# A change to a kernel

A Trainium2 kernel in raw Bass. Each change is traced through the code before it is run; then its result is given, and at the end why.

## The inputs

From the reference program:

~~~python
kernel_name = 'mk_xattn_ffn_d1_seqx_r4_f50d2b'
~~~

The reference program's inputs, by name, type and shape:

~~~text
x: float32 [8, 256, 512]
ctx_2048: float32 [8, 256, 512]
mask_Bx1x2048_fk1: float32 [8, 1, 512]
L0_xattn_Wq: float32 [256, 256]
L0_xattn_bq: float32 [256]
L0_xattn_Wk: float32 [256, 256]
L0_xattn_bk: float32 [256]
L0_xattn_Wv: float32 [256, 256]
L0_xattn_bv: float32 [256]
L0_ffn_gate_w: float32 [8, 512]
L0_ffn_w1: float32 [8, 704, 512]
L0_ffn_w2: float32 [8, 512, 352]
~~~

## The kernel

This version passes the check below. Parts that the changes do not touch are left out, as marked.

~~~python
from contextlib import ExitStack
import numpy as np
import concourse.bass as bass
from concourse import mybir
F32 = mybir.dt.float32
BF16 = mybir.dt.bfloat16
U32 = mybir.dt.uint32
I32 = mybir.dt.int32
ALU = mybir.AluOpType
ACT = mybir.ActivationFunctionType
X = mybir.AxisListType.X
B, C, T = 8, 256, 512
H, D = 16, 16
P = 128
UNITS = B * C // P
UH = P // D
NEG = 1.0e6
SCALE = 1.0 / float(np.sqrt(D))
EPS = 1e-5
E, I = 8, 352
# ... lines 21 to 26 left out
BIAS_ROW = D * len(PAIRS)
MAX_ROW = BIAS_ROW + 1
GROUP = 32
RAW_ROWS = BIAS_ROW + 1
ALL_ROWS = MAX_ROW + 3
# ... lines 32 to 34 left out
WRING = 3
ICHUNKS = [(0, 128), (128, 128), (256, 96)]
# ... lines 37 to 43 stand in the diff
    return 0 <= n < UNITS
def half(n):
    return n % 2
# ... lines 47 to 52 left out
class Count:
    def __init__(self, sem, events, step=1):
        self.sem, self.step, self.no = sem, step, {}
        if callable(events):
            events = [(n, name) for n in range(FIRST, LAST + 1) for name in events(n)]
        for event in events:
            self.no[event] = len(self.no) + 1
    def at(self, n, name, back=0):
        no = self.no.get((n, name))
        return None if no is None or no <= back else (no - back) * self.step
# ... lines 63 to 78 stand in the diff
        max_ = [(n, ("max", m)) for m in pairs_of(n, s)]
        ev += max_[:1]
        if s == 7 and has(n - 2):
            ev.append((n, "ranks"))
# ... lines 83 to 95 stand in the diff
    return [(s, j) for s in range(8) for j in range(4)] if has(n) else []
def build(nc, x, ctxt, mask, maskc, maskd, wq, wk, wv, bq, bk, bv, gate, w1, w2, ident, ut, iotas, out):
    top = ExitStack()
    with top:
        def dram(name, shape, dt):
            return nc.dram_tensor(name, shape, dt, kind="Internal").ap()
        stack_d = dram("stack_d", [2, 2, len(PAIRS), D, UH, T], BF16)
        mf_d = dram("mf_d", [2, T], F32)
        mrow_d = dram("mrow_d", [B, 2, 4, T], BF16)
        pv_d = dram("pv_d", [2, 2, 4, 32, T], F32)
        recip_d = dram("recip_d", [2, UH, T], F32)
# ... lines 107 to 111 left out
        idf = ksb("idf", [P, P], F32)
# ... lines 113 to 120 left out
        def load_expert(eng, e, chunk):
            at = (e % WRING) * WN
            if chunk < 4:
                o = at + chunk * 2 * I
                eng.dma_start(wring[:, o:o + 2 * I], w1[e, chunk * P:chunk * P + P, :]
# ... lines 126 to 135 left out
        experts(nc, load_expert, wring, weights_in, out, routed_d, idf, tab, ends, pairi)
def attention(nc, load_expert, x, ctxt, mask, maskc, maskd, wq, wk, wv, bq, bk, bv, gate, ident, ut, iotas,
              out, stack_d, mf_d, mrow_d, pv_d, recip_d, routed_d, idf, counts, io, tab, ends, pairi, pad):
    st = ExitStack()
    with st:
        def sb(name, shape, dt=F32):
            return st.enter_context(nc.sbuf_tensor(name, shape, dt))
        def sem(name):
            return st.enter_context(nc.semaphore(name))
        upper = sb("upper", [P, P], BF16)
# ... lines 146 to 161 left out
        qkf = sb("qkf", [P, 2, 2, T])
        rest = sb("rest", [P, 2, T])
        parts = sb("parts", [P, 2, 3, T], BF16)
        qk = [sb(f"qk{i}", [P, 2, UH, T], BF16) for i in range(2)]
        qs, ks = ([t[:, side] for t in qk] for side in range(2))
        vp = [sb(f"vp{i}", [P, 4, UH, 32]) for i in range(2)]
# ... lines 168 to 175 stand in the diff
        rb = sb("rb", [P, T])
        xr = sb("xr", [P, T])
# ... lines 178 to 191 left out
        utf = sb("utf", [P, P])
        before = sb("before", [P, E], BF16)
        first = sb("first", [1, E], BF16)
        junk = sb("junk", [P, 2, E])
        f = sb("f", [P, 6, E])
# ... lines 197 to 203 stand in the diff
        posf = sb("posf", [P, 2])
        pos = sb("pos", [P, 2, 2], U32)
        tiles = [st.enter_context(nc.psum_tensor(f"tile{i}", [P, 2, T], F32)) for i in range(NSLOT)]
        sc = [st.enter_context(nc.psum_tensor(f"sc{i}", [P, T], F32)) for i in range(NSC)]
        pvb = st.enter_context(nc.psum_tensor("pvb", [P, T], F32))
# ... lines 209 to 212 left out
        const_loaded = sem("const_loaded")
        const_made = sem("const_made")
        mask_made = sem("mask_made")
        mf_kept = sem("mf_kept")
        qf_in = sem("qf_in")
# ... lines 218 to 221 left out
        def of(ahead, *names):
            return lambda n: list(names) if has(n + ahead) else []
        ready = Count(sem("tile_ready"), TILES)
        drained = Count(sem("tile_drained"), [t for t in TILES if t[1] != "xT"])
        xt_out = Count(sem("xt_out"), of(-2, "xT"))
        scored = Count(sem("scored"), step_events)
        exped = Count(sem("exped"), step_events)
        pved = Count(sem("pved"), of(0, *range(8)))
        pv_out = Count(sem("pv_out"), of(0, 0, 1))
        pv_kept = [Count(sem(f"pv_kept{g}"), of(0, "g"), 16) for g in range(2)]
        x_in = [Count(sem(f"x_in{h}"), lambda n, h=h: ["x"] if has(n + 5) and half(n + 5) == h else [], 16)
                for h in range(2)]
        ctx_in = Count(sem("ctx_in"), lambda n: ["c"] if half(n) and has(n + 3) else [], 32)
        stats = Count(sem("stats"), of(5, "s", "a"))
        rstd = Count(sem("rstd"), of(5, "eps", "pow"))
        normed = Count(sem("normed"), of(5, "n"))
        split = [Count(sem(f"split{side}"), of(3 - side, 0, 1, 2, 3)) for side in range(2)]
# ... lines 239 to 246 stand in the diff
        post_in = Count(sem("post_in"), of(-1, "p"), 32)
        rb_in = Count(sem("rb_in"), of(-1, "rb"), 16)
        post = Count(sem("post"), of(-1, "mul", "x1"))
        x1_kept = Count(sem("x1_kept"), of(-2, "x"), 16)
        stats2 = Count(sem("stats2"), of(-2, "s", "a"))
        rstd2 = Count(sem("rstd2"), of(-2, "eps", "pow"))
        normed2 = Count(sem("normed2"), of(-2, 0, 1))
        choice = Count(sem("choice"), of(-2, "v8", "i8", "i8f", "sel", "selb"))
        gate_exp = Count(sem("gate_exp"), of(-2, "e"))
        place = Count(sem("place"), of(-2, "p0", "pos"))
        summed = Count(sem("summed"), of(-3, "s"))
        counted = sem("counted")
        weight = Count(sem("weight"), of(-3, "t", "ex1", "w0", "w1"))
        routed = Count(sem("routed"), of(-3, 0, 1), 16)
# ... lines 261 to 267 left out
        const = ((idf[:, :], ident),
                 (wv_s[:, :, :], wv.rearrange("(c p) o -> p c o", p=P)),
                 (bv_s[:, :], bv.rearrange("(o c) -> o c", o=1).broadcast_to([P, C])),
                 (mc[:, :, :], maskc),
                 (utf[:, :], ut),
                 (gate_s[:, :, :], gate.rearrange("(c p) e -> p c e", p=P)),
                 (md[:, :, :], maskd))
        CONST = 16 * len(const)
        MADE = 6
# ... lines 277 to 284 stand in the diff
                w = u + 3
                rows_ = slice(batch(w) * C, batch(w) * C + C)
                if (due := ready.at(u - 1, "v")) is not None:
                    sp.wait_ge(ready.sem, due)
                if (due := drained.at(u - 3, "k")) is not None:
                    sp.wait_ge(drained.sem, due)
                sp.dma_start(cin[:, parity(w)], ctxt[rows_, :].rearrange("(c p) t -> p c t", p=P)
                             ).then_inc(ctx_in.sem, 16)
                sp.dma_start(mb[:, parity(w), :], mask[batch(w):batch(w) + 1, :].broadcast_to([P, T])
                             ).then_inc(ctx_in.sem, 16)
            def load_x(u):
                w = u + 5
                if (due := normed.at(u - 2, "n")) is not None:
                    sp.wait_ge(normed.sem, due)
                sp.dma_start(xin[:, half(w), :], x[rows(w), :]).then_inc(x_in[half(w)].sem, 16)
            def stack(w, g):
                if (due := scored.at(w - 2, (4 * g + 3, 3))) is not None:
                    sp.wait_ge(scored.sem, due)
                heads = slice(4 * g, 4 * g + 4)
                sp.dma_start(qk[half(w)][0:BIAS_ROW, :, heads, :],
                             stack_d[half(w), :, :, :, heads, :].rearrange("s i d h t -> (i d) s h t")
                             ).then_inc(stacked[g].sem, 16)
                sp.dma_start(qk[half(w)][BIAS_ROW:BIAS_ROW + 1, :, heads, :],
                             mrow_d[batch(w):batch(w) + 1]).then_inc(stacked[g].sem, 16)
            def keep_split(u, side):
                w = u + 3 - side
                if (due := stacked[1].at(w - 3, "g")) is not None:
                    sp.wait_ge(stacked[1].sem, due)
                sp.wait_ge(split[side].sem, split[side].at(u, 3))
                for first, n, part in RUNS:
                    if side == 0:
                        src = parts[:, 0, part:part + 1, :].broadcast_to([P, n, T])
                    else:
                        src = parts[:, 1, 0:n, :]
                    sp.dma_start(stack_d[half(w), side, first:first + n].rearrange("i d h t -> (d h) i t"), src
                                 ).then_inc(split_kept[side].sem, 16)
            def store_product(u, g):
                sp.wait_ge(pv_out.sem, pv_out.at(u, g))
                if (due := den_in.at(u - 1, "d")) is not None:
                    sp.wait_ge(den_in.sem, due)
                if (due := post_in.at(u - 1, "p")) is not None:
# ... lines 326 to 332 left out
            def load_product(u):
# ... lines 334 to 337 left out
                if (due := rec_made.at(u - 1, "r")) is not None:
                    sp.wait_ge(rec_made.sem, due)
                sp.dma_start(den[:, :], product[:, D, :].rearrange("h (j t) -> h j t", t=32)
                              ).then_inc(den_in.sem, 16)
                if (due := post.at(u - 1, "x1")) is not None:
                    sp.wait_ge(post.sem, due)
                sp.dma_start(num[:, :], product[:, 0:D, :]).then_inc(post_in.sem, 16)
# ... lines 345 to 349 left out
            def load_recip(u):
                sp.wait_ge(rec_kept.sem, rec_kept.at(u, "k"))
                if (due := post.at(u - 1, "mul")) is not None:
# ... lines 353 to 365 stand in the diff
                if u and has(u + 1):
                    stack(u + 1, 1)
                if half(u) and has(u + 3):
                    load_ctx(u)
                if has(u + 5):
                    load_x(u)
                for n in (2 * u - 2, 2 * u - 1):
                    if 0 <= n < WRING * CHUNKS:
# ... lines 374 to 387 stand in the diff
                    sp.wait_ge(split_kept[0].sem, split_kept[0].at(u - 1, "k"))
                    sp.wait_ge(split_kept[1].sem, split_kept[1].at(u, "k"))
# ... lines 390 to 392 left out
                if has(u - 1):
                    load_recip(u)
# ... lines 395 to 401 stand in the diff
                                 ).then_inc(padded, 16)
                sp.dma_start(out[TOKENS:TOKENS + P, :], pad[:, 0:T]).then_inc(padded, 16)
            load_x(-5)
            load_x(-4)
            load_ctx(-3)
            sp.wait_ge(mask_made, 2)
            sp.dma_start(mf_d[:, :], mf[:, :, :]).then_inc(mf_kept, 16)
# ... lines 409 to 418 stand in the diff
                             ).then_inc(mrow_kept, 16)
            keep_split(-3, 0)
            keep_split(-2, 1)
# ... lines 422 to 424 left out
            sp.wait_ge(split_kept[1].sem, split_kept[1].at(-2, "k"))
            stack(0, 0)
# ... lines 427 to 441 stand in the diff
                    sp.wait_ge(const_made, MADE)
# ... lines 443 to 452 left out
        def _(pool):
            def ones_of(h):
                pool.memset(ks[h][96:128, :, :], 1.0).then_inc(ones_made, 1)
                pool.wait_ge(ones_made, 2 * h + 1)
                pool.memset(vp[h][:, :, :, D:], 1.0).then_inc(ones_made, 1)
                pool.wait_ge(ones_made, 2 * h + 2)
            def values_out(u):
                w = u + 1
                pool.wait_ge(const_loaded, CONST)
                pool.wait_ge(drained.sem, drained.at(u, "v"))
                if (due := pved.at(u - 1, 7)) is not None:
                    pool.wait_ge(pved.sem, due)
                pool.tensor_tensor(vp[half(w)][:, :, :, 0:D],
                                   vt[:, :, :].rearrange("p c (h d) -> p c h d", d=D),
                                   mc[:, batch(w), :].rearrange("p (c a b) -> p c a b", a=1, b=1)
                                   .broadcast_to([P, 4, UH, D]), ALU.mult).then_inc(vmade.sem, 1)
            def scatter(u):
                v = u - 3
                pool.wait_ge(const_made, MADE)
                pool.wait_ge(ready.sem, ready.at(u - 1, "ranks"))
                pool.tensor_tensor(before[:, :], before[:, :], selb[:, :], ALU.add).then_inc(summed.sem, 1)
                pool.tensor_copy(xa[:, half(v), :, T + 1:T + 2],
                                 io[:, 80 + v:81 + v].rearrange("p (a o) -> p a o", a=1)
                                 .broadcast_to([P, 2, 1])).then_inc(weight.sem, 1)
# ... lines 477 to 493 left out
            def batch_rstd(u):
                at = ln[:, half(u + 5), :]
                pool.wait_ge(stats.sem, stats.at(u, "a"))
                pool.tensor_scalar(at[:, 9:10], at[:, 7:8], EPS, None, ALU.add).then_inc(rstd.sem, 1)
                pool.wait_ge(rstd.sem, rstd.at(u, "eps"))
                pool.tensor_tensor(at[:, 8:9], at[:, 9:10], io[:, 1:2], ALU.pow).then_inc(rstd.sem, 1)
# ... lines 500 to 504 left out
            def part(u, side):
                w = u + 3 - side
                src = qkf[:, half(w), side, :]
                done = split[side]
                at = u - side
                pool.wait_ge(drained.sem, drained.at(at, "qk"[side]))
                if (due := split_kept[side].at(u - 1, "k")) is not None:
# ... lines 512 to 522 left out
            def residual(u):
# ... lines 524 to 528 left out
                if (due := x1_kept.at(u - 1, "x")) is not None:
                    pool.wait_ge(x1_kept.sem, due)
                if (due := normed2.at(u - 1, 1)) is not None:
# ... lines 532 to 535 left out
            batch_rstd(-5)
            batch_rstd(-4)
# ... lines 538 to 553 stand in the diff
                    values_out(u)
                if has(u - 3):
                    scatter(u)
                if has(u + 5):
                    batch_rstd(u)
                if has(u + 3):
                    part(u, 0)
# ... lines 561 to 564 left out
        def _(act):
            def product_out(u, g):
                act.wait_ge(pved.sem, pved.at(u, 4 * g + 3))
                if (due := pv_kept[g].at(u - 1, "g")) is not None:
                    act.wait_ge(pv_kept[g].sem, due)
                nc.scalar.activation(ov[:, g, :], pvb[:, :], ACT.Copy).then_inc(pv_out.sem, 1)
            def transposed_out(u):
                act.wait_ge(ready.sem, ready.at(u, "xT"))
                if (due := drained.at(u - 1, "logits")) is not None:
                    act.wait_ge(drained.sem, due)
                nc.scalar.activation(xt[:, :, :], tiles[TILE_NO[u, "xT"] % NSLOT][:, 0, :]
                                     .rearrange("p (c o) -> p c o", c=4), ACT.Copy).then_inc(xt_out.sem, 1)
            def gate_weight(u):
                act.wait_ge(choice.sem, choice.at(u, "v8"))
                if (due := weight.at(u, "w1")) is not None:
# ... lines 580 to 582 left out
            def unit(u):
                for s in range(8):
                    for j in range(4):
                        if has(u):
                            act.wait_ge(scored.sem, scored.at(u, (s, j)))
                            if j == 0 and (due := pved.at(u, s, back=2)) is not None:
                                act.wait_ge(pved.sem, due)
                            nc.scalar.activation(pr[s % 2][:, j, :], sc[(32 * u + 4 * s + j) % NSC][:, :],
# ... lines 591 to 599 left out
            for dst, src, loaded in early:
# ... lines 601 to 607 stand in the diff
        @block.vector
        def _(dve):
            def batch_stats(u, step):
                w = u + 5
                if not has(w):
                    return
                at = ln[:, half(w), :]
                if step == 0:
                    dve.wait_ge(x_in[half(w)].sem, x_in[half(w)].at(u, "x"))
                    if (due := normed.at(u - 2, "n")) is not None:
                        dve.wait_ge(normed.sem, due)
                    dve.bn_stats(at[:, 0:6], xin[:, half(w), :]).then_inc(stats.sem, 1)
                if step == 1:
                    dve.wait_ge(stats.sem, stats.at(u, "s"))
                    dve.bn_aggr(at[:, 6:8], at[:, 0:6]).then_inc(stats.sem, 1)
            def normalize(u):
                w = u + 5
                if not has(w):
                    return
                at = ln[:, half(w), :]
                dve.wait_ge(rstd.sem, rstd.at(u, "pow"))
                if (due := ready.at(w - 7 + half(w + 1), "q")) is not None:
                    dve.wait_ge(ready.sem, due)
                dve.tensor_scalar(xh[:, parity(w), half(w), :], xin[:, half(w), :], at[:, 6:7], at[:, 8:9],
                                  ALU.subtract, ALU.mult).then_inc(normed.sem, 1)
            def token_normalize(u, j):
                v = u - 2
                if not has(v):
                    return
                dve.wait_ge(rstd2.sem, rstd2.at(u, "pow"))
                if j == 0 and (due := routed.at(u - 1, 1)) is not None:
                    dve.wait_ge(routed.sem, due)
                dve.tensor_scalar(xa[:, half(v), j, 0:T], x1[:, half(v), :], l2[:, 6:7], l2[:, 8:9],
                                  ALU.subtract, ALU.mult).then_inc(normed2.sem, 1)
            def token_stats(u, step):
                v = u - 2
                if not has(v):
                    return
                if step == 0:
                    dve.wait_ge(post.sem, post.at(u - 1, "x1"))
                    if (due := normed2.at(u - 1, 1)) is not None:
                        dve.wait_ge(normed2.sem, due)
                    dve.bn_stats(l2[:, 0:6], x1[:, half(v), :]).then_inc(stats2.sem, 1)
                if step == 1:
                    dve.wait_ge(stats2.sem, stats2.at(u, "s"))
                    dve.bn_aggr(l2[:, 6:8], l2[:, 0:6]).then_inc(stats2.sem, 1)
            def reciprocals(u, step):
# ... lines 655 to 659 left out
                if step == 1:
                    dve.wait_ge(rec_made.sem, rec_made.at(u, "r"))
                    if (due := rec_kept.at(u - 1, "k")) is not None:
# ... lines 663 to 665 left out
            def tile_of(u, name):
                dve.wait_ge(ready.sem, ready.at(u, name))
                return tiles[TILE_NO[u, name] % NSLOT]
            def maximum(u, j):
# ... lines 670 to 696 stand in the diff
                    return
                if step == 0:
                    dve.tensor_copy(lg[:, :], tile_of(u, "logits")[:, 0, 0:E]).then_inc(drained.sem, 1)
                if step == 1:
                    dve.wait_ge(drained.sem, drained.at(u, "logits"))
                    if (due := gate_exp.at(u - 1, "e")) is not None:
# ... lines 703 to 710 left out
                if step == 4:
                    dve.wait_ge(choice.sem, choice.at(u, "i8f"))
                    dve.tensor_tensor(sel[:, :, :], io[:, 8:16].rearrange("p (a e) -> p a e", a=1)
                                      .broadcast_to([P, 2, E]),
                                      i8f[:, 0:2].rearrange("p (j o) -> p j o", o=1).broadcast_to([P, 2, E]),
                                      ALU.is_equal).then_inc(choice.sem, 1)
                if step == 5:
                    dve.wait_ge(choice.sem, choice.at(u, "sel"))
                    if (due := summed.at(u, "s")) is not None:
                        dve.wait_ge(summed.sem, due)
                    dve.tensor_tensor(selb[:, :], sel[:, 0, :], sel[:, 1, :], ALU.add).then_inc(choice.sem, 1)
            def rows_of(u, step):
# ... lines 723 to 725 left out
                if step == 0:
                    t = tile_of(u, "ranks")
                    for j in range(2):
                        dve.scalar_tensor_tensor(out=junk[:, j, :], in0=sel[:, j, :], scalar=1.0,
                                                 in1=t[:, 0, 0:E], op0=ALU.mult, op1=ALU.mult,
                                                 accum_out=posf[:, j:j + 1]
                                                 ).then_inc((place, drained)[j].sem, 1)
                if step == 1:
                    dve.wait_ge(place.sem, place.at(u, "p0"))
                    dve.wait_ge(drained.sem, drained.at(u, "ranks"))
                    if (due := routed.at(u - 1, 1)) is not None:
                        dve.wait_ge(routed.sem, due)
                    dve.tensor_copy(pos[:, half(v), :], posf[:, :]).then_inc(place.sem, 1)
            def projection_out(u, side):
                w = u + 3
                if not has(w):
                    return
                t = tile_of(u, "qk"[side])
                dve.wait_ge(ctx_in.sem, ctx_in.at(w - 3 - half(w), "c"))
                if (due := split[side].at(u - 2 + side, 1)) is not None:
                    dve.wait_ge(split[side].sem, due)
                dve.scalar_tensor_tensor(
                    out=qkf[:, half(w), side, :], in0=t[:, 0, :],
                    scalar=bqk[:, side, half(w):half(w) + 1], in1=mb[:, parity(w), :],
                    op0=ALU.add, op1=ALU.mult).then_inc(drained.sem, 1)
            def values_out(u):
                w = u + 1
                if not has(w):
                    return
                t = tile_of(u, "v")
                if (due := vmade.at(u - 1, "v")) is not None:
                    dve.wait_ge(vmade.sem, due)
                dve.tensor_tensor(vt[:, :, :], t[:, 0, :].rearrange("p (c o) -> p c o", c=4),
# ... lines 759 to 803 stand in the diff
                at_ = [0]
# ... lines 805 to 820 left out
                num_n = io[0:1, 32:32 + NT].rearrange("p (n o) -> p n o", o=1).broadcast_to(nt_e)
# ... lines 822 to 825 left out
                do(dve.tensor_tensor(g0, g2, f[0:1, CUM:CUM + 1, :].broadcast_to(nt_e), ALU.is_ge))
                do(dve.tensor_tensor(g1, g0, f[0:1, SEG:SEG + 1, :].broadcast_to(nt_e), ALU.mult))
# ... lines 828 to 844 left out
            def key_parts(u):
                w = u + 2
                src = qkf[:, half(w), 1, :]
                dve.wait_ge(drained.sem, drained.at(u - 1, "k"))
# ... lines 849 to 858 left out
            dve.memset(pad[:, 0:T + 1], 0.0).then_inc(const_made, 1)
            dve.memset(ones[:, :], 1.0).then_inc(const_made, 1)
            dve.memset(before[:, :], 0.0).then_inc(const_made, 1)
            for u in (-5, -4):
                batch_stats(u, 0)
                batch_stats(u, 1)
            normalize(-5)
            normalize(-4)
            dve.wait_ge(io_in, 16)
            dve.tensor_copy(first[:, :], io[0:1, 16:24]).then_inc(const_made, 1)
            dve.tensor_scalar(pad[:, T + 1:T + 2], io[:, 0:1], float(TOKENS), None, ALU.add
                              ).then_inc(const_made, 1)
# ... lines 871 to 875 left out
            projection_out(-3, 0)
            dve.wait_ge(wk_in, 32)
            projection_out(-3, 1)
            dve.tensor_copy(mrow[:, 0, :], mall[:, :]).then_inc(mask_made, 1)
            dve.tensor_scalar(mrow[:, 1, :], mall[:, :], 1.0, NEG / SCALE, ALU.subtract, ALU.mult
                              ).then_inc(mask_made, 1)
# ... lines 882 to 910 stand in the diff
            dve.tensor_copy(counts[:, :], tiles[0][:, 0, 0:E]).then_inc(counted, 1)
# ... lines 912 to 914 left out
        def _(pe):
            def slot(u, name):
                i = TILE_NO[u, name]
                if i >= NSLOT:
                    last = TILES[i - NSLOT]
                    if last[1] == "xT":
                        pe.wait_ge(xt_out.sem, xt_out.at(*last))
                    else:
                        pe.wait_ge(drained.sem, drained.at(*last))
                return tiles[i % NSLOT]
            def scores(u, s, j):
                g, c = s // 4, s % 4
                h = 4 * g + j
# ... lines 928 to 934 stand in the diff
                                 ks[half(u)][0:ALL_ROWS, h, c * P:c * P + P],
                                 qs[half(u)][0:ALL_ROWS, h, :], start=True, stop=True
                                 ).then_inc(scored.sem, 1)
# ... lines 938 to 944 stand in the diff
                    last = nc.tensor.matmul(t[:, i, :], qs[half(w)][0:RAW_ROWS, h, c * P:c * P + P],
                                            ks[half(w)][0:RAW_ROWS, h, :], start=True, stop=True)
# ... lines 947 to 958 stand in the diff
                if s == 0:
                    pe.wait_ge(vmade.sem, vmade.at(u - 1, "v"))
                    if (due := pv_out.at(u - 1, 1)) is not None:
# ... lines 962 to 965 left out
                for i in range(4):
                    last = nc.tensor.matmul(pvb[32 * i:32 * i + 32, :], vp[half(u)][:, c, 4 * g + i, :],
                                            pr[s % 2][:, i, :], start=(c == 0), stop=(c == 3))
                last.then_inc(pved.sem, 1)
            def project(u, side):
                w = u + 3
                if not has(w):
                    return
                t = slot(u, "qk"[side])
                if side == 0:
                    pe.wait_ge(normed.sem, normed.at(w - 4 - half(w), "n"))
                else:
                    pe.wait_ge(ctx_in.sem, ctx_in.at(w - 3 - half(w), "c"))
                weight, source = ((wq_s, xh), (wk_s, cin))[side]
                for c in range(2):
                    last = nc.tensor.matmul(t[:, 0, :], weight[:, c, half(w) * P:half(w) * P + P],
                                            source[:, parity(w), c, :], start=(c == 0), stop=(c == 1))
                last.then_inc(ready.sem, 1)
            def values(u):
                w = u + 1
                if not has(w):
                    return
                t = slot(u, "v")
                for s in range(4):
                    for c in range(2):
                        last = nc.tensor.matmul(t[:, 0, s * P:s * P + P],
                                                cin[:, parity(w), c, s * P:s * P + P],
                                                wv_s[:, c, half(w) * P:half(w) * P + P],
                                                start=(c == 0), stop=(c == 1))
                last.then_inc(ready.sem, 1)
            def transpose_tokens(u):
# ... lines 997 to 999 left out
                t = slot(u, "xT")
                for c in range(4):
                    last = nc.tensor.transpose(t[:, 0, c * P:c * P + P],
                                               xa[:, half(u), 0, c * P:c * P + P], idf[:, :])
                last.then_inc(ready.sem, 1)
            def logits(u):
# ... lines 1006 to 1008 left out
                t = slot(u, "logits")
                for c in range(4):
                    last = nc.tensor.matmul(t[:, 0, 0:E], xt[:, c, :], gate_s[:, c, :],
                                            start=(c == 0), stop=(c == 3))
                last.then_inc(ready.sem, 1)
            def ranks(u):
# ... lines 1015 to 1017 left out
                t = slot(u, "ranks")
                if (due := summed.at(u, "s")) is not None:
                    pe.wait_ge(summed.sem, due)
                nc.tensor.matmul(t[:, 0, 0:E], ones[0:1, :], first[:, :], start=True, stop=False)
# ... lines 1022 to 1033 stand in the diff
                    if has(u):
                        scores(u, s, 0)
                        scores(u, s, 1)
                    for m in todo[:1]:
                        raw_scores(u, m)
# ... lines 1039 to 1045 left out
                    if s == 7:
                        ranks(u)
# ... lines 1048 to 1056 stand in the diff
                        project(u, 0)
                    if s == 4:
                        transpose_tokens(u)
# ... lines 1060 to 1066 stand in the diff
            project(-3, 0)
            pe.wait_ge(wk_in, 32)
# ... lines 1069 to 1088 stand in the diff
            pe.wait_ge(drained.sem, drained.total())
            nc.tensor.matmul(tiles[0][:, 0, 0:E], ones[:, :], before[:, :], start=True, stop=True).then_inc(counted, 1)
def experts(nc, load_expert, wring, weights_in, out, routed_d, idf, tab, ends, pairi):
    st = ExitStack()
    with st:
        def sb(name, shape, dt=F32):
            return st.enter_context(nc.sbuf_tensor(name, shape, dt))
        def sem(name):
            return st.enter_context(nc.semaphore(name))
# ... lines 1098 to 1101 left out
        at = sb("at", [P, len(ICHUNKS), P])
# ... lines 1103 to 1149 left out
        def _(dve):
# ... lines 1151 to 1195 left out
            last = last_tile(dve)
# ... lines 1197 to 1232 left out
        def _(pe):
            count = pairs(pe)
            def transpose_rows(n, k):
# ... lines 1236 to 1238 left out
                for c in range(4):
                    last = nc.tensor.transpose(xtp[:, c * P:c * P + P], xl[:, k, c * P:c * P + P], idf[:, :])
                last.then_inc(xt_ready, 1)
            def project(k, off, dst, o, done):
                for c in range(4):
                    last = nc.tensor.matmul(dst[:, 0:I], xt[k][:, c, :],
                                            wring[:, bass.ds(off + (c * 2 * I + o), I)],
                                            start=(c == 0), stop=(c == 3))
                last.then_inc(done, 1)
# ... lines 1248 to 1256 left out
            def transpose_act(n, k):
# ... lines 1258 to 1260 left out
                for c, (o, w) in enumerate(ICHUNKS):
                    last = nc.tensor.transpose(atp[0:w, c * P:c * P + P], ac[:, k, o:o + w], idf[:, :])
                last.then_inc(at_ready, 1)
            def down(n, k):
# ... lines 1265 to 1268 left out
                for c, (o, w) in enumerate(ICHUNKS):
                    last = nc.tensor.matmul(dp[:, :], at[0:w, c, :], wring[0:w, bass.ds(off + (W1N + c * T), T)],
                                            start=(c == 0), stop=(c == len(ICHUNKS) - 1))
                last.then_inc(down_done, 1)
# ... lines 1273 to 1284 left out
            last = last_tile(pe)
# ... lines 1286 to 1325 left out
~~~

## The check

Each version is built for the chip and then run in the instruction-level simulator with its race detector on. The run must end, and the outputs must be finite and agree with the reference within bounds. A version can fail by a data race, a semaphore race, a deadlock, NaN or inf, wrong values, a read of memory that it has not written, or a refusal by the build. The simulator fills memory that was never written with NaN and refuses most reads of bytes that still belong to an earlier tile. The race detector takes semaphore waits and drains, with what follows from them, as order. Queue order serves between TensorE's matmuls and transposes, except in the row-tile case below; on another engine it does not order a compute instruction's write after an earlier compute instruction's read, whatever the distance. It also counts as data races, when nothing orders them, two engines on one PSUM bank and 32-partition quadrant, reads included; two matmuls from different row tiles of one tiling mode into one bank and quadrant; and two Pool instructions in which different Q7 cores both read or both write the same 16 partitions, the cores being counted from each operand's start partition. A wait on an engine's compute instruction covers its earlier compute instructions. Most reads of SBUF or PSUM bytes last written under another tensor's name are refused, padding included.

## Change 1, to the kernel above

~~~diff
--- before.py
+++ after.py
@@ -37,7 +37,7 @@
 FIRST, LAST = -5, UNITS + 2
 CHUNKS = 6
 NPAIR = 16
-LEAD = 4
+LAG = 4
 NSLOT = 2
 NSC = 3
 def has(n):
@@ -63,16 +63,16 @@
     def total(self):
         return self.step * len(self.no)
 def pairs_of(n, s):
-    first = LEAD + 2 * s
-    if first < NPAIR:
-        return [first, first + 1] if has(n + 1) else []
-    return [first - NPAIR, first - NPAIR + 1] if has(n + 2) else []
+    first = 2 * s - LAG
+    if first < 0:
+        return [first + NPAIR, first + NPAIR + 1] if has(n) else []
+    return [first, first + 1] if has(n + 1) else []
 def unit_of(n, m):
-    return n + 1 if m >= LEAD else n + 2
+    return n if m >= NPAIR - LAG else n + 1
 def fillers(n, s):
     return ((["v"] if s == 1 and has(n + 1) else []) + (["q"] if s == 3 and has(n + 3) else [])
             + (["xT"] if s == 4 and has(n - 2) else []) + (["logits"] if s == 5 and has(n - 2) else [])
-            + (["maxT"] if s == 6 and has(n + 1) else []) + (["k"] if s == 7 and has(n + 3) else []))
+            + ([("maxT", 1)] if s == 2 and has(n) else []) + ([("maxT", 0)] if s == 6 and has(n + 1) else []) + (["k"] if s == 7 and has(n + 3) else []))
 def tile_events(n):
     ev = []
     for s in range(8):
@@ -83,13 +83,12 @@
         ev += max_[1:]
         ev += [(n, name) for name in fillers(n, s)]
         if n == 0 and s == 0:
+            ev.append((-1, "k"))
+        if n == 0 and s == 2:
             ev.append((-1, "q"))
-        if n == 0 and s == 2:
-            ev.append((-1, "k"))
     return ev
-FIRST_TILES = ([(-3, "q"), (-3, "k"), (-2, "q"), (-2, "k")] + [(-2, ("max", m)) for m in range(LEAD)]
-               + [(-1, ("max", m)) for m in range(LEAD, NPAIR)] + [(-1, "maxT"), (-1, ("max", 0)), (-1, ("max", 1)),
-               (-1, "v"), (-1, ("max", 2)), (-1, ("max", 3))])
+FIRST_TILES = ([(-3, "q"), (-3, "k"), (-2, "q"), (-2, "k")] + [(-1, ("max", m)) for m in range(8)]
+               + [(-1, "v"), (-1, ("maxT", 0))] + [(-1, ("max", m)) for m in range(8, NPAIR - LAG)])
 TILES = FIRST_TILES + [tile for n in range(LAST + 1) for tile in tile_events(n)]
 TILE_NO = {tile: i for i, tile in enumerate(TILES)}
 def step_events(n):
@@ -168,8 +167,8 @@
         pr = [sb(f"pr{i}", [P, 4, T]) for i in range(2)]
         ov = sb("ov", [P, 2, T])
         mx = sb("mx", [P, 2, 32])
-        mxr = sb("mxr", [32, P])
-        mxt = sb("mxt", [32, 3, P], BF16)
+        mxr = sb("mxr", [16, P])
+        mxt = sb("mxt", [16, 3, P], BF16)
         den = sb("den", [P, 32])
         rec = sb("rec", [P, 2, 32])
         num = sb("num", [P, T])
@@ -197,7 +196,7 @@
         fi = sb("fi", [P, 2, E], I32)
         padrow = sb("padrow", [1, E], I32)
         ge = sb("ge", [1, 3, NT * E])
-        qf = pr[0][:, :, :].rearrange("p (g s) t -> p g s t", g=2)
+        qf = pr[0][:, 0:2, :]
         mf = ge[:, :, :].rearrange("o a b -> o (a b)")[:, 0:2 * T].rearrange("o (s t) -> o s t", s=2)
         tf = sb("tf", [1, 8, NT])
         pairf = sb("pairf", [1, 2])
@@ -239,8 +238,8 @@
         split_kept = [Count(sem(f"split_kept{side}"), of(3 - side, "k"), 3 * 16) for side in range(2)]
         stacked = [Count(sem(f"stacked{g}"), of(2 - g, "g"), 32) for g in range(2)]
         vmade = Count(sem("vmade"), of(1, "v"))
-        maxsplit = Count(sem("maxsplit"), of(1, "p0", "p1", "p2"))
-        maxrows = Count(sem("maxrows"), of(1, "m"), 48)
+        maxsplit = Count(sem("maxsplit"), lambda n: [(g, i) for g in (1, 0) if has(n + 1 - g) for i in range(3)])
+        maxrows = Count(sem("maxrows"), lambda n: [g for g in (1, 0) if has(n + 1 - g)], 48)
         den_in = Count(sem("den_in"), of(-1, "d"), 16)
         rec_made = Count(sem("rec_made"), of(-1, "r", "m"))
         rec_kept = Count(sem("rec_kept"), of(-1, "k"), 16)
@@ -277,8 +276,8 @@
         def heads_in(eng, heads):
             eng.wait_ge(drained.sem, drained.at(-3, "k"))
             for h in heads:
-                at = GROUP * (h % 4)
-                eng.dma_start(qf[at:at + D, h // 4, :, :], qkf[h::UH, 0, :, :]).then_inc(qf_in, 16)
+                at = GROUP * h
+                eng.dma_start(qf[at:at + D, :, :], qkf[h::UH, 0, :, :]).then_inc(qf_in, 16)
         @block.sync
         def _(sp):
             def load_ctx(u):
@@ -353,13 +352,13 @@
                     sp.wait_ge(post.sem, due)
                 sp.dma_start(rb[:, :], recip_d[half(u - 1)].rearrange("h (o t) -> h o t", o=1)
                               .broadcast_to([UH, D, T])).then_inc(rb_in.sem, 16)
-            def keep_maxima(u):
-                w = u + 1
-                sp.wait_ge(maxsplit.sem, maxsplit.at(u, "p2"))
-                if (due := scored.at(u - 1, (7, 3))) is not None:
+            def keep_maxima(u, g):
+                w = u + 1 - g
+                sp.wait_ge(maxsplit.sem, maxsplit.at(u, (g, 2)))
+                if (due := scored.at(w - 2, (4 * g + 3, 3))) is not None:
                     sp.wait_ge(scored.sem, due)
                 for i in range(3):
-                    sp.dma_start(qs[half(w)][MAX_ROW + i:MAX_ROW + i + 1, :, :]
+                    sp.dma_start(qs[half(w)][MAX_ROW + i:MAX_ROW + i + 1, 4 * g:4 * g + 4, :]
                                  .rearrange("o h (c t) -> o (h c) t", t=P), mxt[:, i, :]
                                  ).then_inc(maxrows.sem, 16)
             def unit(u):
@@ -374,14 +373,17 @@
                         load_expert(sp, n // CHUNKS, n % CHUNKS)
                 if has(u - 1):
                     store_product(u - 1, 1)
-                if u == 0:
-                    keep_split(-1, 0)
                 if has(u + 2):
                     keep_split(u, 1)
+                if u == 0:
+                    keep_maxima(0, 1)
+                    keep_split(-1, 0)
                 if has(u - 1):
                     load_product(u)
                 if has(u - 2):
                     store_x1(u)
+                if u and has(u):
+                    keep_maxima(u, 1)
                 if has(u - 1):
                     store_recip(u)
                 if has(u + 2):
@@ -395,7 +397,7 @@
                 if has(u + 3):
                     keep_split(u, 0)
                 if has(u + 1):
-                    keep_maxima(u)
+                    keep_maxima(u, 0)
             def pads():
                 for i in range(4):
                     sp.dma_start(routed_d[E * CAP + i * P:E * CAP + (i + 1) * P, :], pad[:, :]
@@ -409,10 +411,9 @@
             load_x(-3)
             load_x(-2)
             sp.wait_ge(mf_kept, 16)
-            for g in range(2):
-                sp.dma_start(qf[D::GROUP, g, :, :], mf_d.rearrange("(o s) t -> o s t", o=1).broadcast_to([4, 2, T])
-                             ).then_inc(qf_in, 16)
-            heads_in(sp, range(4))
+            sp.dma_start(qf[D::GROUP, :, :], mf_d.rearrange("(o s) t -> o s t", o=1).broadcast_to([4, 2, T])
+                         ).then_inc(qf_in, 16)
+            heads_in(sp, range(2))
             sp.wait_ge(mask_made, 4)
             for side in range(2):
                 sp.dma_start(mrow_d[:, side], mrow[:, side:side + 1, :].broadcast_to([B, 4, T])
@@ -427,15 +428,15 @@
             stack(0, 1)
             keep_split(-2, 0)
             load_ctx(-1)
-            load_x(-1)
             keep_split(-1, 1)
+            keep_maxima(-1, 0)
             sp.wait_ge(ones_made, 3)
             sp.wait_ge(split_kept[0].sem, split_kept[0].at(-2, "k"))
             sp.wait_ge(split_kept[1].sem, split_kept[1].at(-1, "k"))
             for g in range(2):
                 sp.wait_ge(stacked[g].sem, stacked[g].at(g - 2, "g"))
                 stack(1, g)
-            keep_maxima(-1)
+            load_x(-1)
             for u in range(LAST + 1):
                 unit(u)
                 if u == 1:
@@ -538,16 +539,17 @@
             pool.wait_ge(normed.sem, normed.at(-4, "n"))
             ones_of(1)
             part(-3, 0)
-            batch_rstd(-3)
-            batch_rstd(-2)
             part(-2, 0)
             part(-1, 1)
             values_out(-1)
-            batch_rstd(-1)
-            part(-1, 0)
+            batch_rstd(-3)
+            batch_rstd(-2)
             for u in range(LAST + 1):
                 if has(u + 2):
                     part(u, 1)
+                if u == 0:
+                    part(-1, 0)
+                    batch_rstd(-1)
                 if has(u - 2):
                     token_rstd(u)
                 if has(u + 1):
@@ -601,7 +603,7 @@
                 act.dma_start(dst, src).then_inc(loaded, 16)
             for dst, src in const:
                 act.dma_start(dst, src).then_inc(const_loaded, 16)
-            heads_in(act, range(4, 8))
+            heads_in(act, range(2, 4))
             act.wait_ge(const_made, MADE)
             for u in range(FIRST, LAST + 1):
                 unit(u)
@@ -670,27 +672,28 @@
                 w = unit_of(u, j)
                 if not has(w):
                     return
-                if j == 0 and (due := ready.at(u - 1, "maxT")) is not None:
+                if j == 0 and (due := ready.at(u - 1, ("maxT", 1))) is not None:
                     dve.wait_ge(ready.sem, due)
                 t = tile_of(u, ("max", j))
                 cols = mx[:, half(w), 2 * j:2 * j + 2]
-                if w == 0:
-                    at = 4 * (4 * (j // 8) + 2 - 2 * (j % 2)) + j % 8 // 2
+                if w == 0 and j < 8:
+                    at = 4 * (2 - 2 * (j % 2)) + j // 2
                     cols = mx[:, 0, at:at + 5:4]
                 dve.tensor_reduce(cols, t[:, :, :], X, ALU.max, negate=True
                                   ).then_inc(drained.sem, 1)
-            def split_maxima(u):
-                if not has(u + 1):
-                    return
-                t = tile_of(u, "maxT")[0:32, 0, 0:P]
-                if (due := maxrows.at(u - 1, "m")) is not None:
+            def split_maxima(u, g):
+                w = u + 1 - g
+                if not has(w):
+                    return
+                t = tile_of(u, ("maxT", g))[0:16, 0, 0:P]
+                if (due := maxrows.at(u - 1 + g, 1 - g)) is not None:
                     dve.wait_ge(maxrows.sem, due)
                 dve.tensor_copy(mxt[:, 0, :], t).then_inc(maxsplit.sem, 1)
-                dve.wait_ge(maxsplit.sem, maxsplit.at(u, "p0"))
+                dve.wait_ge(maxsplit.sem, maxsplit.at(u, (g, 0)))
                 dve.tensor_tensor(mxr[:, :], t, mxt[:, 0, :], ALU.subtract).then_inc(drained.sem, 1)
-                dve.wait_ge(drained.sem, drained.at(u, "maxT"))
+                dve.wait_ge(drained.sem, drained.at(u, ("maxT", g)))
                 dve.tensor_copy(mxt[:, 1, :], mxr[:, :]).then_inc(maxsplit.sem, 1)
-                dve.wait_ge(maxsplit.sem, maxsplit.at(u, "p1"))
+                dve.wait_ge(maxsplit.sem, maxsplit.at(u, (g, 1)))
                 dve.tensor_tensor(mxt[:, 2, :], mxr[:, :], mxt[:, 1, :], ALU.subtract).then_inc(maxsplit.sem, 1)
             def choose(u, step):
                 if not has(u - 2):
@@ -759,45 +762,49 @@
                                   bv_s[:, half(w) * P:half(w) * P + P].rearrange("p (a o) -> p a o", a=1)
                                   .broadcast_to([P, 4, P]), ALU.add).then_inc(drained.sem, 1)
             def unit(u):
-                maximum(u, 4)
-                maximum(u, 5)
+                maximum(u, 12)
+                maximum(u, 13)
+                if u == 0:
+                    projection_out(-1, 1)
+                    batch_stats(-1, 0)
+                    batch_stats(-1, 1)
+                maximum(u, 14)
+                token_stats(u, 0)
+                maximum(u, 15)
+                token_stats(u, 1)
+                values_out(u)
+                maximum(u, 0)
+                token_normalize(u, 0)
+                maximum(u, 1)
+                token_normalize(u, 1)
+                split_maxima(u, 1)
                 if u == 0:
                     projection_out(-1, 0)
-                maximum(u, 6)
-                token_stats(u, 0)
-                maximum(u, 7)
-                token_stats(u, 1)
-                values_out(u)
-                maximum(u, 8)
-                token_normalize(u, 0)
-                maximum(u, 9)
-                token_normalize(u, 1)
-                if u == 0:
-                    projection_out(-1, 1)
-                maximum(u, 10)
+                    normalize(-1)
+                maximum(u, 2)
                 batch_stats(u, 0)
                 reciprocals(u, 0)
-                maximum(u, 11)
+                maximum(u, 3)
                 batch_stats(u, 1)
                 reciprocals(u, 1)
                 projection_out(u, 0)
-                maximum(u, 12)
-                maximum(u, 13)
-                maximum(u, 14)
+                maximum(u, 4)
+                maximum(u, 5)
+                maximum(u, 6)
                 normalize(u)
-                maximum(u, 15)
+                maximum(u, 7)
                 choose(u, 0)
                 choose(u, 1)
                 choose(u, 2)
                 choose(u, 3)
-                maximum(u, 0)
+                maximum(u, 8)
                 choose(u, 4)
-                maximum(u, 1)
+                maximum(u, 9)
                 choose(u, 5)
-                split_maxima(u)
-                maximum(u, 2)
+                split_maxima(u, 0)
+                maximum(u, 10)
                 rows_of(u, 0)
-                maximum(u, 3)
+                maximum(u, 11)
                 rows_of(u, 1)
                 projection_out(u, 1)
             def plan_tiles():
@@ -882,29 +889,22 @@
             key_parts(-2)
             projection_out(-2, 0)
             projection_out(-2, 1)
-            for j in range(LEAD):
-                maximum(-2, j)
+            for j in range(4):
+                maximum(-1, j)
+            dve.wait_ge(const_loaded, CONST)
+            dve.tensor_copy(upper[:, :], utf[:, :]).then_inc(const_made, 1)
+            dve.wait_ge(const_made, MADE)
+            for j in range(4, 8):
+                maximum(-1, j)
+            values_out(-1)
+            split_maxima(-1, 0)
+            for j in range(8, NPAIR - LAG):
+                maximum(-1, j)
             for u in (-3, -2):
                 batch_stats(u, 0)
                 batch_stats(u, 1)
-            dve.wait_ge(const_loaded, CONST)
-            dve.tensor_copy(upper[:, :], utf[:, :]).then_inc(const_made, 1)
-            dve.wait_ge(const_made, MADE)
-            for j in range(LEAD, 8):
-                maximum(-1, j)
             normalize(-3)
             normalize(-2)
-            for j in range(8, NPAIR):
-                maximum(-1, j)
-            split_maxima(-1)
-            maximum(-1, 0)
-            maximum(-1, 1)
-            values_out(-1)
-            maximum(-1, 2)
-            maximum(-1, 3)
-            batch_stats(-1, 0)
-            batch_stats(-1, 1)
-            normalize(-1)
             for u in range(LAST + 1):
                 unit(u)
             dve.wait_ge(counted, 1)
@@ -928,7 +928,9 @@
                 if u == 0 and c == 0 and j == 0:
                     pe.wait_ge(stacked[g].sem, stacked[g].at(g - 2, "g"))
                 if s == 0 and j == 0:
-                    pe.wait_ge(maxrows.sem, maxrows.at(u - 1, "m"))
+                    pe.wait_ge(maxrows.sem, maxrows.at(u - 1, 0))
+                if s == 4 and j == 0:
+                    pe.wait_ge(maxrows.sem, maxrows.at(u, 1))
                 if (due := exped.at(u, (s, j), back=NSC)) is not None:
                     pe.wait_ge(exped.sem, due)
                 nc.tensor.matmul(sc[(32 * u + 4 * s + j) % NSC][:, :],
@@ -938,7 +940,7 @@
             def raw_scores(u, m):
                 w = unit_of(u, m)
                 if m % 8 == 0:
-                    pe.wait_ge(stacked[m // 8].sem, stacked[m // 8].at(u, "g"))
+                    pe.wait_ge(stacked[m // 8].sem, stacked[m // 8].at(w - 2 + m // 8, "g"))
                 t = slot(u, ("max", m))
                 for i in range(2):
                     h, c = (2 * m + i) // 4, (2 * m + i) % 4
@@ -947,12 +949,11 @@
                 last.then_inc(ready.sem, 1)
             def first_raw(u, m):
                 t = slot(u, ("max", m))
-                g, c, j = m // 8, m % 8 // 2, 2 - 2 * (m % 2)
+                c, j = m // 2, 2 - 2 * (m % 2)
                 for i in range(2):
                     at = GROUP * (j + i)
-                    both = qf[at:at + D + 1, g, :, :]
-                    last = nc.tensor.matmul(t[:, i, :], both[:, 0, c * P:c * P + P], both[:, 1, :],
-                                            start=True, stop=True)
+                    last = nc.tensor.matmul(t[:, i, :], qf[at:at + D + 1, 0, c * P:c * P + P],
+                                            qf[at:at + D + 1, 1, :], start=True, stop=True)
                 last.then_inc(ready.sem, 1)
             def product(u, s):
                 g, c = s // 4, s % 4
@@ -1022,12 +1023,14 @@
                 nc.tensor.matmul(t[:, 0, 0:E], upper[:, :], selb[:, :], start=False, stop=False)
                 nc.tensor.matmul(t[:, 0, 0:E], ones[:, :], before[:, :], start=False, stop=True
                                  ).then_inc(ready.sem, 1)
-            def transpose_maxima(u):
-                if not has(u + 1):
-                    return
-                pe.wait_ge(drained.sem, drained.at(u, ("max", NPAIR - 1)))
-                t = slot(u, "maxT")
-                nc.tensor.transpose(t[0:32, 0, 0:P], mx[:, half(u + 1), :], idf[:, :]).then_inc(ready.sem, 1)
+            def transpose_maxima(u, g):
+                w = u + 1 - g
+                if not has(w):
+                    return
+                pe.wait_ge(drained.sem, drained.at(u, ("max", 8 * g + 7)))
+                t = slot(u, ("maxT", g))
+                nc.tensor.transpose(t[0:16, 0, 0:P], mx[:, half(w), 16 * g:16 * g + 16], idf[:, :]
+                                    ).then_inc(ready.sem, 1)
             def unit(u):
                 for s in range(8):
                     todo = pairs_of(u, s)
@@ -1048,9 +1051,11 @@
                     for m in todo[1:]:
                         raw_scores(u, m)
                     if u == 0 and s == 0:
+                        project(-1, 1)
+                    if s == 2:
+                        transpose_maxima(u, 1)
+                    if u == 0 and s == 2:
                         project(-1, 0)
-                    if u == 0 and s == 2:
-                        project(-1, 1)
                     if s == 1:
                         values(u)
                     if s == 3:
@@ -1060,7 +1065,7 @@
                     if s == 5:
                         logits(u)
                     if s == 6:
-                        transpose_maxima(u)
+                        transpose_maxima(u, 0)
                     if s == 7:
                         project(u, 1)
             pe.wait_ge(wq_in, 32)
@@ -1069,20 +1074,16 @@
             project(-3, 1)
             project(-2, 0)
             project(-2, 1)
-            pe.wait_ge(qf_in, 10 * 16)
-            for m in range(LEAD):
-                first_raw(-2, m)
-            for m in range(LEAD, NPAIR):
+            pe.wait_ge(qf_in, 5 * 16)
+            for m in range(8):
                 first_raw(-1, m)
             pe.wait_ge(const_loaded, CONST)
+            values(-1)
             pe.wait_ge(const_made, MADE)
             pe.wait_ge(ones_made, 4)
-            transpose_maxima(-1)
-            raw_scores(-1, 0)
-            raw_scores(-1, 1)
-            values(-1)
-            raw_scores(-1, 2)
-            raw_scores(-1, 3)
+            transpose_maxima(-1, 0)
+            for m in range(8, NPAIR - LAG):
+                raw_scores(-1, m)
             for u in range(LAST + 1):
                 unit(u)
             pe.wait_ge(summed.sem, summed.total())
~~~

### Trace

1. Hunks in order.
- `LEAD` becomes `LAG = 4`; `pairs_of`, `unit_of`, `fillers`, `tile_events` and `FIRST_TILES` give a new tile order, with two `maxT` tiles per unit.
- `mxr` and `mxt` shrink to 16 partitions; `qf` shrinks to `pr[0][:, 0:2, :]`.
- `maxsplit` and `maxrows` get events per head group g.
- `heads_in` loads one head per call entry, heads 0 to 3 only.
- `keep_maxima(u, g)` writes four heads; sp `unit` and the sp prologue are reordered (`load_x(-1)` last).
- Pool prologue: `batch_rstd(-3)`, `batch_rstd(-2)` and `batch_rstd(-1)` and `part(-1, 0)` move.
- ACT loads heads 2 and 3.
- DVE: `maximum`, `split_maxima(u, g)`, `unit` and prologue reordered.
- PE: `scores` waits, `raw_scores` wait, `first_raw`, `transpose_maxima(u, g)`, `unit`, prologue.

2. Does the PE order match TILES? Prologue TILES: q,k(-3), q,k(-2), max 0..7, v, maxT0, max 8..11. PE issues `project` four times, `first_raw` 0..7, `values(-1)`, `transpose_maxima(-1, 0)`, `raw_scores` 8..11: the same. Unit 0: s=0 gives max 12, 13, then (-1,"k"); s=1 gives 14, 15, v; s=2 gives 0, 1, maxT1, (-1,"q"); s=3 gives 2, 3, q; s=6 gives 8, 9, maxT0; s=7 gives 10, ranks, 11, k. PE and DVE both follow it, so `ready` and `drained` counts mean what they name.

3. Is `qf_in` reachable? One mf DMA, two from sp and two from ACT make five, 80, and PE waits `5 * 16`. Heads sit at partitions 0, 32, 64 and 96, with the mf row at 16, 48, 80 and 112. `first_raw` m=0 uses heads 2, 3 and chunk 0; DVE stores at `4 * 2 + 0` = 8 and 12, which are heads 2 and 3, chunk 0. m=7 uses heads 0, 1, chunk 3, stored at 3 and 7. The mapping agrees.

4. Are the stacked inputs awaited? `stacked[0]` event n belongs to unit n+2 and `stacked[1]` event n to unit n+1. `raw_scores(-1, 8)` has w=0 and waits `stacked[1].at(-1)`, which is `stack(0, 1)`. `raw_scores(0, 0)` has w=1 and waits `stacked[0].at(-1)`, which is `stack(1, 0)`. Pairs 12..15 read a half already awaited at m=8 in the preceding unit. All closed by `.at(w - 2 + m // 8, "g")`.

5. Can `mx` be overwritten before its transpose? `maximum(u, 0)` waits `ready.at(u - 1, ("maxT", 1))`; PE's earlier instructions are covered by that wait, so the (u-2, g=0) transpose is finished too. The transposes wait for max 7 or max 15 of the same unit index, and a DVE wait covers the earlier maxima, including 8..11 of the preceding unit.

6. Does the prologue progress? Pool's `part(-2, 0)`, `part(-1, 1)` and `values_out(-1)` rest on `drained` events that DVE gives before `batch_stats(-3)`. DVE's `normalize(-3)` needs `batch_rstd(-3)`, behind `values_out(-1)`, whose `drained.at(-1, "v")` has been given. sp's last prologue item `load_x(-1)` waits `normed.at(-3)`; everything DVE needs for that has been issued by then, `stack(0, 1)` included. `keep_maxima(-1, 0)` waits `maxsplit.at(-1, (0, 2))`, given by `split_maxima(-1, 0)`. No cycle here.

7. In unit 0, DVE does max 12, 13, `projection_out(-1, 1)`, `batch_stats(-1, ·)`, max 14, 15, `values_out(0)`, max 0, 1. `ctx_in.at(-1)` is met by `load_ctx(-1)`, `x_in` by `load_x(-1)`. `scores(0, 0, 0)` waits `maxrows.at(-1, 0)`. DVE therefore comes to `split_maxima(0, 1)`.

8. Number `maxrows`. Its events are `[g for g in (1, 0) if has(n + 1 - g)]`, step 48. n=-1: g=1 needs `has(-1)`, false; g=0 needs `has(0)`, true, so (-1,0) is event 1, value 48. n=0: (0,1) is 2, value 96; (0,0) is 3, value 144. n=1: 192 and 240.

9. Which event frees `mxt` for each split? DVE order is split(-1,0), split(0,1), split(0,0), split(1,1). Before split(0,1) the stored copy to await is (-1,0), value 48. The printed line is `maxrows.at(u - 1 + g, 1 - g)`. With u=0, g=1 it evaluates to `maxrows.at(0, 0)`, value 144, which is not None, so DVE runs `dve.wait_ge(maxrows.sem, 144)`.

10. Who can bring the semaphore to 144? `keep_maxima(-1, 0)` gives 48. `keep_maxima(0, 1)` would give 96, but it first waits `maxsplit.at(0, (1, 2))`, incremented by the last instruction of `split_maxima(0, 1)`, which stands behind the DVE wait. `keep_maxima(0, 0)` comes later on sp and waits `maxsplit.at(0, (0, 2))`, later still on DVE. No other line in view increments `maxrows`. DVE waits for sp and sp waits for DVE, at 48 of 144. PE then stops at s=4 on `maxrows.at(0, 1)` = 96, and ACT follows.

11. Is the wait perhaps absent in u=-1? `split_maxima(-1, 0)` asks `maxrows.at(-2, 1)`, which has no event, and passes; that first use is harmless. For g=0 in a later unit the line gives (u-1, 1), which is older than the copy (u, 1) that actually reads `mxt`; for u=0, (-1, 1) does not exist, so there is no wait there. That would be a write-after-read race on `mxt`, but it lies behind the stuck wait.

12. Could anything fail earlier? The unit 0 reordering keeps buffers ordered: `projection_out(-1, 1)` overwrites `qkf` half 0 only after `ready` of `first_raw` tiles, which PE issued after `qf_in` reached 80, and after `split[1].at(-2, 1)`. `normalize(-1)` waits `ready.at(-2, "q")` for xh. `keep_maxima(-1, 0)` writes rows outside RAW_ROWS. Transposing `[P, 16]` into 16 PSUM partitions matches the 16-partition `mxt`. Nothing printed fails sooner.

13. Forecast: the circular wait is certain on every schedule and is met in unit 0, before the possible `mxt` race of step 11. The run is expected to stop with DVE, sp and PE waiting on one another.

Verdict before the run: it deadlocks (chance of passing: 2 in 100).

### Result

The version deadlocked.

~~~text
DeadlockException: Deadlock detected!
simulate(): machine quiescent with 39 timeline(s) still parked — deadlock:
  core 0 I-1110: parked on SemWait { wait: SyncWait { sync_type: semaphore, id: 122, ant_name: Some("tile_drained"), wait_mode: sem_ge_imm, wait_value: Some(28), wait_reg: None }, receive_overhead_ns: 8 }
  core 0 I-119: parked on SemWait { wait: SyncWait { sync_type: semaphore, id: 143, ant_name: Some("maxsplit"), wait_mode: sem_ge_imm, wait_value: Some(6), wait_reg: None }, receive_overhead_ns: 0 }
  core 0 I-2001: parked on SemWait { wait: SyncWait { sync_type: semaphore, id: 124, ant_name: Some("scored"), wait_mode: sem_ge_imm, wait_value: Some(15), wait_reg: None }, receive_overhead_ns: 8 }
  core 0 I-3432: parked on SemWait { wait: SyncWait { sync_type: semaphore, id: 144, ant_name: Some("maxrows"), wait_mode: sem_ge_imm, wait_value: Some(144), wait_reg: None }, receive_overhead_ns: 7 }
  core 0 I-5228: parked on SemWait { wait: SyncWait { sync_type: semaphore, id: 122, ant_name: Some("tile_drained"), wait_mode: sem_ge_imm, wait_value: Some(27), wait_reg: None }, receive_overhead_ns: 29 }
[cut]
~~~

## Trying a fix

Steps 9 to 11 found it: I-3432, parked on `maxrows` at 144, is `split_maxima(0, 1)`; I-119, on `maxsplit` at 6, is `keep_maxima(0, 1)`. The index `u - g` names the preceding copy for either g, which also closes step 11's missing order. The message is cut.

~~~diff
--- before.py
+++ after.py
@@ -687,5 +687,5 @@
                     return
                 t = tile_of(u, ("maxT", g))[0:16, 0, 0:P]
-                if (due := maxrows.at(u - 1 + g, 1 - g)) is not None:
+                if (due := maxrows.at(u - g, 1 - g)) is not None:
                     dve.wait_ge(maxrows.sem, due)
                 dve.tensor_copy(mxt[:, 0, :], t).then_inc(maxsplit.sem, 1)
~~~

Group 1 now waits for copy (u - 1, 0), 48 in unit 0, and group 0 for (u, 1), 96 there; both precede the split in sp's order. The wait also orders `mxr`, because each copy follows the last `maxsplit` of its group. Risk: `keep_maxima(u, 1)` must get through before `split_maxima(u, 0)`; of DVE, its printed predecessors need only earlier work. Left-out lines and orderings hidden behind unit 0 remain the main doubt. Chance of passing: 80 in 100.

The patched version passed the check.

The run confirms that naming the preceding copy ends the circular wait; the patched version was not run on a chip. The patch cures the fault and gives up no part of the change. The try's "closes step 11's missing order" is false: for g=0, PE's `maxrows.at(u, 1)` wait at s=4, before the transpose at s=6, already gave that order. By the same waits, changing the index for g=1 alone would also do (not run).

## Why change 1 failed

The rule comes from the code's counting: none of the increments that a wait needs may depend on work that stands behind the wait. The Trainium skill's page on debugging hangs lists unsatisfiable semaphore waits as a cause, so a chip would hang too (not run). The kernel before the change had one split per unit, and `maxrows.at(u - 1, "m")` always named the earlier one.

The trace in hindsight. The forecast was right, decided by steps 8 to 10. Step 10 is false in "PE then stops at s=4 on `maxrows.at(0, 1)` = 96": PE stops at s=3, after 14 scores, in the slot wait for max 2, `tile_drained` 27. Step 2 is false in "s=7 gives 10, ranks, 11, k" for unit 0: `has(n - 2)` is false at n=0, so there is no ranks tile. Step 11 is false in "That would be a write-after-read race on `mxt`" for g=0: PE waits for `maxrows.at(u, 1)` at s=4, before it issues `transpose_maxima(u, 0)` at s=6, and `split_maxima(u, 0)` waits for that transpose's `ready`, so the copies of (u,1) have landed before `mxt` is written again. The pass settles for the simulator that the remaining reordering of steps 3 to 7 and 12 is sound.

To carry over. When one buffer's per-unit use is split into two alternating group uses, list the uses in program order and check each guard's index for each group value: it must never name the use that it guards or a later one, and where it names a use older than the immediately earlier one, something else, such as another wait or an explicit drain, must order that earlier use.
